# A change to a kernel

A Trainium2 kernel in raw Bass. Each change is traced through the code before it is run; then its result is given, and at the end why.

## The kernel

This version passes the check below. Parts that the changes do not touch are left out, as marked.

~~~python
from contextlib import ExitStack
import concourse.bass as bass
from concourse import mybir
F32 = mybir.dt.float32
F32R = mybir.dt.float32r
BF16 = mybir.dt.bfloat16
U8 = mybir.dt.uint8
ACT = mybir.ActivationFunctionType
ALU = mybir.AluOpType
AX = mybir.AxisListType
P = 128
B, S, D = 2, 512, 128
CTX = 154
HEADS, DH = 16, 64
PAIRS = HEADS // 2
UNITS = B * PAIRS
SCALE = DH ** -0.5
EPS = 1e-5
QT = S // P
REM = CTX - P
RW = 32
MAIN = P + S
KT = MAIN // P
KEYS = MAIN + RW
HALF = KEYS // 2
C_MAIN, C_LAT, C_REM2 = RW, RW + P, RW + MAIN
C_ALL = C_REM2 + 2 * RW
E_N, INTER = 16, 64
GROUPS, TOPK_GROUPS, TOPK = 4, 2, 4
GE = E_N // GROUPS
CH = E_N * INTER // P
W13 = (E_N + 1) * INTER
CHUNKS = [(0, c) for c in range(CH + 1)] + [(1, CH)] + [(1, c) for c in range(CH)]
NCH = CH + 1
BIG = 1e30
STU = 1 + 2 * KT
def build(nc, ctx, xt, xT, cx, mask, maskT, lngb, wqkv, wo, gate_w, gate_b, w1, w3, w2, ws2, ident, sel, own, out):
    def sb(name, shape, dt=F32):
        return ctx.enter_context(nc.sbuf_tensor(name, shape, dt))
    def sem(name):
        return ctx.enter_context(nc.semaphore(name))
# ... lines 42 to 62 left out
    QA = [sb(f"QA{u}", [P, 2, S], F32R) for u in range(2)]
    QB = [sb(f"QB{u}", [DH + 4, 2, S], F32R) for u in range(2)]
    KA = [sb(f"KA{u}", [P, 2, MAIN + P], F32R) for u in range(2)]
    KB = [sb(f"KB{u}", [DH + 4, 2, MAIN + P], F32R) for u in range(2)]
    V = [sb(f"V{u}", [P, KT, P]) for u in range(2)]
    VR = [sb(f"VR{u}", [P, P]) for u in range(2)]
    nm = sb("nm", [P, QT, 2])
    nmp = sb("nmp", [P, QT, 2, 2], BF16)
    PR = [sb(f"PR{u}", [P, KT, 2, S]) for u in range(2)]
    PRr = [sb(f"PRr{u}", [P, S]) for u in range(2)]
    SUM = [sb(f"SUM{u}", [P, 2, S]) for u in range(2)]
    oraw = sb("oraw", [P, S])
    rden = sb("rden", [P, S])
    on = sb("on", [P, S])
    gw = sb("gw", [P, E_N])
    gbias = sb("gbias", [P, E_N])
    w1s = sb("w1s", [P, W13])
    w3s = sb("w3s", [P, W13])
    w2s = sb("w2s", [P, CH + 1, D])
    sel_f = sb("sel_f", [RW + E_N, CH * P])
    sel_r = sb("sel_r", [RW + E_N, CH * P], F32R)
    low4 = sb("low4", [P, GROUPS, GROUPS])
    again = sb("again", [P, QT, E_N])
    top8 = sb("top8", [P, QT, 8])
    more = sb("more", [P, QT, E_N])
    same = sb("same", [P, QT, E_N])
    nth = sb("nth", [P, QT, E_N])
    left = sb("left", [P, QT, 1])
    x2n = sb("x2n", [P, QT, D])
    x2T = sb("x2T", [P, B, S])
    sc = sb("sc", [P, QT, E_N])
    sm_ = sb("sm_", [P, QT, E_N])
    gmx = sb("gmx", [P, QT, GROUPS])
    cmp_g = sb("cmp_g", [P, QT, GROUPS, GROUPS])
    eq_g = sb("eq_g", [P, QT, GROUPS, GROUPS])
    keep = sb("keep", [P, QT, GROUPS])
    comb = sb("comb", [P, QT, E_N])
    cparts = [sb(f"cparts{b}", [RW + E_N, S], F32R) for b in range(B)]
    sil = [sb(f"sil{u}", [P, S]) for u in range(2)]
    hT = [sb(f"hT{u}", [P, S]) for u in range(3)]
    res = sb("res", [P, B, S])
    def pb(name, banks):
        return ctx.enter_context(nc.psum_tensor(name, [P, banks * 512], F32))
    psM = pb("psM", 2)
    psJ = pb("psJ", 2)
    psT = pb("psT", 2)
    psO = pb("psO", 1)
    psX = pb("psX", 1)
    psMJ = [t[:, :].rearrange("p (a n) -> p a n", a=2) for t in (psM, psJ)]
    ld_x, ld_c, ld_s, ld_k, ld_w, ld_f = (sem(n) for n in ("ld_x", "ld_c", "ld_s", "ld_k", "ld_w", "ld_f"))
    ld_qkv, ld_wo, ld_x1, ld_m, ld_mT, ld_sel = (sem(n) for n in ("ld_qkv", "ld_wo", "ld_x1", "ld_m", "ld_mT", "ld_sel"))
    mask_ready, rsd_ready, pool_normed, sel_ready, comb_hi = (
        sem(n) for n in ("mask_ready", "rsd_ready", "pool_normed", "sel_ready", "comb_hi"))
    bias_ready, con_normed = sem("bias_ready"), sem("con_normed")
    var_ready, sd_ready, pre_pe, pre_pool = sem("var_ready"), sem("sd_ready"), sem("pre_pe"), sem("pre_pool")
    rows_normed, kv_ready, consts_ready = sem("rows_normed"), sem("kv_ready"), sem("consts_ready")
    k_done, q_done, v_done = sem("k_done"), sem("q_done"), sem("v_done")
    sm_done, mrow_done, st_done, pv_done = sem("sm_done"), sem("mrow_done"), sem("st_done"), sem("pv_done")
    den_done, wo_done = sem("den_done"), sem("wo_done")
    m_out, o_out, q_hi, k_hi, k_copied, v_out, exp_done = (
        sem(n) for n in ("m_out", "o_out", "q_hi", "k_hi", "k_copied", "v_out", "exp_done"))
    q_lo, k_lo, max_done, m_hi, m_split, rden_done, on_done, acc_done = (
        sem(n) for n in ("q_lo", "k_lo", "max_done", "m_hi", "m_split", "rden_done", "on_done", "acc_done"))
    sum_step, sum_done = sem("sum_step"), sem("sum_done")
    x2_turned, x2_back, gate_logits, comb_turned = (sem(n) for n in ("x2_turned", "x2_back", "gate_logits", "comb_turned"))
    x2_stats, x2_normed, comb_done, parts_done = (sem(n) for n in ("x2_stats", "x2_normed", "comb_done", "parts_done"))
    x2_sd, x2_ready, scores_done = sem("x2_sd"), sem("x2_ready"), sem("scores_done")
    up_done, cb_done, y_done = sem("up_done"), sem("cb_done"), sem("y_done")
    sil_done, h_part, h_done, res_done = sem("sil_done"), sem("h_part"), sem("h_done"), sem("res_done")
    stored = sem("stored")
    def turn_bank(b):
        return psM[:, 0:512] if b == 0 else psX[:, :]
    def sum_bank(b):
        return (psO, psX)[b][:, :]
    def routed(g):
        return g - sum(c == CH for _, c in CHUNKS[:g])
    def back_bank(b):
        return psM[:, 512:1024] if b == 0 else psX[:, :]
    lat = [[(x_tok[:, QT * b + t, :], P, t) for t in range(QT)] for b in range(B)]
    con = [[(c_tok[:, b, 0, :], P, QT), (c_tok[0:REM, b, 1, :], REM, QT + 1)] for b in range(B)]
    block = ctx.enter_context(nc.Block())
    PREP_POOL = 3 + 2 + 2 + 8 + 2
    PREP_MASK = PREP_POOL + 7
    TOK = B * QT
    @block.sync
    def _(sp):
        x_tiles = xt.rearrange("(t p) d -> p t d", p=P)
        sp.dma_start(x_tok[:, 0:QT, :], x_tiles[:, 0:QT, :]).then_inc(ld_x, 16)
        sp.dma_start(c_tok[:, :, 0, :], cx[:, 0:P, :].rearrange("b p d -> p b d")).then_inc(ld_c, 16)
        sp.wait_ge(pre_pool, 3)
        sp.dma_start(c_tok[0:REM, :, 1, :], cx[:, P:CTX, :].rearrange("b p d -> p b d")).then_inc(ld_c, 16)
        sp.dma_start(mrow_u8[:, :, :], mask.partition_broadcast(P)).then_inc(ld_m, 16)
        sp.dma_start(own_f[DH:DH + 4, :, :], own).then_inc(ld_k, 16)
        sp.dma_start(wq[:, :, :], wqkv[0]).then_inc(ld_qkv, 16)
        sp.dma_start(x_tok[:, QT:TOK, :], x_tiles[:, QT:TOK, :]).then_inc(ld_x1, 16)
        sp.dma_start(mcol_u8[:, 0, :], maskT[0:P, :]).then_inc(ld_mT, 16)
        for h in range(2):
            sp.dma_start(mcol_u8[RW * h:RW * h + REM, 1, :], maskT[P:CTX, :]).then_inc(ld_mT, 16)
        sp.dma_start(wop[:, :], wo[0]).then_inc(ld_wo, 16)
        sp.dma_start(acc[:, :, :], xT.rearrange("d (b s) -> d b s", b=B)).then_inc(ld_w, 16)
        sp.dma_start(sel_f[:, :], sel).then_inc(ld_sel, 16)
        sp.dma_start(gw[:, :], gate_w).then_inc(ld_f, 16)
        sp.dma_start(gbias[:, :], gate_b.partition_broadcast(P)).then_inc(ld_f, 16)
        sp.dma_start(w1s[:, :], w1).then_inc(ld_f, 16)
        sp.dma_start(w3s[:, :], w3).then_inc(ld_f, 16)
        sp.dma_start(w2s[:, 0:CH, :], w2.rearrange("(c p) d -> p c d", p=P)).then_inc(ld_f, 16)
        sp.dma_start(w2s[0:INTER, CH, :], ws2).then_inc(ld_f, 16)
        sp.wait_ge(v_done, 1)
        sp.dma_start(wq[:, :, :], wqkv[1]).then_inc(ld_qkv, 16)
        def next_weights(u, qkv_src, wo_src):
            sp.wait_ge(v_done, u + 1)
            sp.dma_start(wq[:, :, :], qkv_src).then_inc(ld_qkv, 16)
            sp.wait_ge(wo_done, u)
            sp.dma_start(wop[:, :], wo_src).then_inc(ld_wo, 16)
        def pair_of(w, p):
            return w[bass.ds(p, 1)].rearrange("o k n m -> (o k) n m") if w is wqkv else \
                w[bass.ds(p, 1)].rearrange("o k n -> (o k) n")
        with sp.Fori(1, PAIRS - 1) as p:
            next_weights(p, pair_of(wqkv, p + 1), pair_of(wo, p))
        next_weights(PAIRS - 1, wqkv[0], wo[PAIRS - 1])
        with sp.Fori(0, PAIRS - 1) as p:
            next_weights(p + PAIRS, pair_of(wqkv, p + 1), pair_of(wo, p))
        sp.wait_ge(wo_done, UNITS - 1)
# ... lines 186 to 189 left out
        sp.wait_ge(stored, 16 * B)
    @block.gpsimd
    def _(pool):
        nc.gpsimd.memset(eps[:, :], EPS).then_inc(pre_pool, 1)
        nc.gpsimd.memset(c_tok[0:RW, :, 1, :], 0.0).then_inc(pre_pool, 1)
        nc.gpsimd.memset(mcol_u8[:, :, :], 0).then_inc(pre_pool, 1)
        nc.gpsimd.memset(low4[:, :, :], 1.0).then_inc(pre_pool, 1)
        nc.gpsimd.memset(again[:, :, :], 1.0).then_inc(pre_pool, 1)
        for u in range(2):
            nc.gpsimd.memset(VR[u][:, :], 0.0).then_inc(pre_pool, 1)
        for u in range(2):
            for t, rows in ((KA[u], P), (KB[u], DH + 4)):
                nc.gpsimd.memset(t[0:rows, 0, KEYS:].bitcast(F32), 0.0).then_inc(pre_pool, 1)
                nc.gpsimd.memset(t[0:rows, 1, 0:RW].bitcast(F32), 0.0).then_inc(pre_pool, 1)
        for u in range(2):
            nc.gpsimd.memset(cparts[u][:, :].bitcast(F32), 0.0).then_inc(pre_pool, 1)
        pool.wait_ge(pre_pool, PREP_POOL)
        nc.gpsimd.memset(ones[:, :], 1.0).then_inc(pre_pool, 1)
        nc.gpsimd.memset(again[:, :, 0:1], 0.0).then_inc(pre_pool, 1)
        nc.gpsimd.affine_select(out=low4[:, :, :], in_=low4[:, :, :], compare_op=ALU.is_gt, fill=0.0, base=0,
                                pattern=[[1, GROUPS], [-1, GROUPS]], channel_multiplier=0).then_inc(pre_pool, 1)
        pool.wait_ge(ld_m, 16)
        nc.gpsimd.tensor_copy(valid[:, :, RW:], mrow_u8[:, :, 0:P]).then_inc(mask_ready, 1)
        nc.gpsimd.tensor_copy(valid[:, :, 0:REM], mrow_u8[:, :, P:]).then_inc(mask_ready, 1)
        nc.gpsimd.memset(valid[:, :, REM:RW], 0.0).then_inc(mask_ready, 1)
        pool.wait_ge(mask_ready, 3)
        nc.gpsimd.tensor_scalar(lat0[:, :, :], valid[:, :, :], -1.0, 1.0, ALU.mult, ALU.add).then_inc(mask_ready, 1)
        pool.wait_ge(ld_mT, 16 * 3)
        nc.gpsimd.tensor_scalar(kbias[:, :, :], mcol_u8[:, :, :], -1.0, BIG, ALU.add, ALU.mult).then_inc(bias_ready, 1)
        for level in range(2):
            pool.wait_ge(rsd_ready, level + 1)
            for src, rows, k in lat[1]:
                nc.gpsimd.tensor_scalar(src, src, mv[0:rows, 1, k, 0:1], sd[0:rows, 1, k:k + 1],
                                        ALU.subtract, ALU.mult).then_inc(pool_normed, 1)
        def sums(u, par):
            step = u * 5
            s, pr, rest = SUM[par], PR[par], PRr[par]
            pool.wait_ge(exp_done, u * STU + 5)
            nc.gpsimd.tensor_tensor(s[:, :, :], pr[:, 0], pr[:, 1], ALU.add).then_inc(sum_step, 1)
            for h in range(2):
                pool.wait_ge(sum_step, step + 1 + h)
                r = slice(RW * h, RW * h + REM)
                nc.gpsimd.tensor_tensor(s[r, h, :], s[r, h, :], rest[r, :], ALU.add).then_inc(sum_step, 1)
            for t in range(2, KT):
                pool.wait_ge(exp_done, u * STU + 3 + 2 * t)
                pool.wait_ge(sum_step, step + 1 + t)
                nc.gpsimd.tensor_tensor(s[:, :, :], s[:, :, :], pr[:, t], ALU.add)\
                    .then_inc(sum_step if t < KT - 1 else sum_done, 1)
        with pool.Fori(0, PAIRS) as i:
            sums(2 * i, 0)
            sums(2 * i + 1, 1)
    @block.scalar
    def _(act):
        act.wait_ge(pre_pool, 1)
        nc.scalar.activation(warm[:, :], eps[:, :], ACT.Sqrt)
        act.dma_start(idf[:, :], ident).then_inc(ld_s, 16)
        act.dma_start(gb[:, :], lngb).then_inc(ld_s, 16)
        def deviations(b, k0, k1, count):
            act.wait_ge(var_ready, count)
            nc.scalar.activation(sd[:, b, k0:k1], mv[:, b, k0:k1, 1], ACT.Sqrt, bias=eps[:, 0:1]).then_inc(sd_ready, 1)
        deviations(0, 0, QT, 1)
        deviations(0, QT, QT + 2, 2)
        deviations(0, 0, QT, 3)
        act.wait_ge(ld_s, 32)
        nc.scalar.activation(idb[:, :], idf[:, :], ACT.Copy)
        act.wait_ge(ld_k, 16)
        for u in range(2):
            for h in range(2):
                last = nc.scalar.activation(KB[u][DH:DH + 4, h, RW * h:RW * h + KEYS], own_f[DH:DH + 4, h, :], ACT.Copy)
            if u == 0:
                deviations(1, 0, QT + 2, 4)
        last.then_inc(consts_ready, 1)
        def q_high(u, nb):
            act.wait_ge(q_done, u + 1)
            for h in range(2):
                nc.scalar.activation(QA[nb][0:DH, h, :], psM[DH * h:DH * h + DH, 0:S], ACT.Copy).then_inc(q_hi, 1)
        def k_high(u, nb, h):
            if h == 0:
                act.wait_ge(k_done, u + 1)
            dst = KA[nb][0:DH, h, RW * h:RW * h + KEYS]
            src = psJ[DH * h:DH * h + DH, (RW if h == 0 else 0):][:, 0:KEYS]
            nc.scalar.activation(dst, src, ACT.Copy).then_inc(k_hi, 1)
        def q_copy(u, nb, h):
            if h == 0:
                act.wait_ge(q_hi, 2 * u + 2)
            nc.scalar.activation(QB[nb][0:DH, h, :], QA[nb][0:DH, h, :].bitcast(F32), ACT.Copy)
        def k_copy(u, nb, h):
            if h == 0:
                act.wait_ge(k_hi, 2 * u + 2)
            dst = KA[nb][DH:P, h, RW * h:RW * h + KEYS]
            src = KA[nb][0:DH, h, RW * h:RW * h + KEYS]
            last = nc.scalar.activation(dst, src.bitcast(F32), ACT.Copy)
            if h == 1:
                last.then_inc(k_copied, 1)
        def v_copy(u, nb, bank):
            act.wait_ge(v_done, u + 1)
            nc.scalar.activation(V[nb][:, :, :].rearrange("p k n -> p (k n)"), bank[:, 0:KT * P], ACT.Copy)
            for h in range(2):
                r = slice(RW * h, RW * h + REM)
                last = nc.scalar.activation(VR[nb][r, DH * h:DH * h + DH],
                                            bank[r, KT * P + DH * h:KT * P + DH * h + DH], ACT.Copy)
            last.then_inc(v_out, 1)
        def exp_tile(u, par, b, n):
            act.wait_ge(st_done, u * STU + n + 1)
            bank = (par * STU + n) % 2
            src = psT[:, bank * 512:bank * 512 + S]
            if n == 0:
                last = nc.scalar.activation(PRr[par][:, :], src, ACT.Exp, bias=kbias[:, 1, b:b + 1],
                                            scale=SCALE)
            elif n <= 2:
                last = nc.scalar.activation(PR[par][:, 0, n - 1, :], src, ACT.Exp, bias=kbias[:, 0, b:b + 1], scale=SCALE)
            else:
                last = nc.scalar.activation(PR[par][:, (n - 1) // 2, (n - 1) % 2, :], src, ACT.Exp, scale=SCALE)
            last.then_inc(exp_done, 1)
        def o_copy(u):
            act.wait_ge(pv_done, u + 1)
            nc.scalar.activation(oraw[:, :], psO[:, :], ACT.Copy).then_inc(o_out, 1)
        def unit(u, par, b, prev=True, first=False):
            other = 1 - par
            if prev:
                if not first:
                    act.wait_ge(on_done, u - 1)
                o_copy(u - 1)
            act.wait_ge(mrow_done, u + 1)
            for h in range(2):
                last = nc.scalar.activation(QB[par][DH:DH + 4, h, :], psX[DH:DH + 4, :], ACT.Copy)
            last.then_inc(m_out, 1)
            q_high(u + 1, other)
            exp_tile(u, par, b, 0)
            k_high(u + 1, other, 0)
            exp_tile(u, par, b, 1)
            k_high(u + 1, other, 1)
            exp_tile(u, par, b, 2)
            k_copy(u + 1, other, 0)
            exp_tile(u, par, b, 3)
            k_copy(u + 1, other, 1)
            exp_tile(u, par, b, 4)
            v_copy(u + 1, other, psJ)
            exp_tile(u, par, b, 5)
            exp_tile(u, par, b, 6)
            q_copy(u + 1, other, 0)
            exp_tile(u, par, b, 7)
            q_copy(u + 1, other, 1)
            exp_tile(u, par, b, 8)
            exp_tile(u, par, b, 9)
            exp_tile(u, par, b, 10)
        def token_deviations(b):
            act.wait_ge(x2_stats, b + 1)
            nc.scalar.activation(sd[:, b, 0:QT], mv[:, b, 0:QT, 1], ACT.Sqrt, bias=eps[:, 0:1]).then_inc(x2_sd, 1)
        def tokens_back(b):
            act.wait_ge(x2_back, b + 1)
            nc.scalar.activation(x2T[:, b, :], back_bank(b)[:, 0:S], ACT.Copy).then_inc(x2_ready, 1)
        def gate_exp(b):
            act.wait_ge(gate_logits, b + 1)
            nc.scalar.activation(sc[:, :, :].rearrange("p t e -> p (t e)"), turn_bank(b)[:, 0:QT * E_N], ACT.Exp,
                                 scale=-1.0).then_inc(scores_done, 1)
        def comb_high(b):
            act.wait_ge(comb_turned, b + 1)
            nc.scalar.activation(cparts[b][0:E_N, :], back_bank(b)[0:E_N, 0:S], ACT.Copy).then_inc(comb_hi, 1)
        act.wait_ge(pre_pool, PREP_POOL)
        q_high(0, 0)
        k_high(0, 0, 0)
        k_high(0, 0, 1)
        k_copy(0, 0, 0)
        k_copy(0, 0, 1)
        deviations(1, 0, QT, 5)
        v_copy(0, 0, psT)
        q_copy(0, 0, 0)
        q_copy(0, 0, 1)
        act.wait_ge(bias_ready, 1)
        nc.scalar.activation(warm[:, :], kbias[:, 0, 0:1], ACT.Exp)
        unit(0, 0, 0, prev=False)
        unit(1, 1, 0, first=True)
        unit(2, 0, 0)
        with act.Fori(1, 3) as i:
            unit(2 * i + 1, 1, 0)
            unit(2 * i + 2, 0, 0)
        unit(7, 1, 0)
        unit(8, 0, 1)
        with act.Fori(4, 7) as i:
            unit(2 * i + 1, 1, 1)
            unit(2 * i + 2, 0, 1)
        act.wait_ge(on_done, UNITS - 2)
        o_copy(UNITS - 2)
        act.wait_ge(mrow_done, UNITS)
        for h in range(2):
            last = nc.scalar.activation(QB[1][DH:DH + 4, h, :], psX[DH:DH + 4, :], ACT.Copy)
        last.then_inc(m_out, 1)
        token_deviations(0)
        exp_tile(UNITS - 1, 1, 1, 0)
# ... lines 380 to 391 left out
        comb_high(0)
        act.wait_ge(on_done, UNITS - 1)
        o_copy(UNITS - 1)
        def silu(g):
            c = CHUNKS[g][1]
            rows = P if c < CH else INTER
            act.wait_ge(up_done, g + 1)
            if g >= 2:
                act.wait_ge(h_done, g - 1)
            nc.scalar.activation(sil[g % 2][0:rows, :], psM[0:rows, (g % 2) * 512:(g % 2) * 512 + S],
                                 ACT.Silu).then_inc(sil_done, 1)
        for g in range(len(CHUNKS)):
            silu(g)
            if g == 4:
                token_deviations(1)
            elif g == 6:
                tokens_back(1)
            elif g == 7:
                gate_exp(1)
            elif g == 9:
                comb_high(1)
    @block.vector
    def _(dve):
        link = [0]
        link_sem = sem("dve_link")
        def linked(ins):
            link[0] += 1
            ins.then_inc(link_sem, 1)
            dve.wait_ge(link_sem, link[0])
        linked(nc.vector.memset(mv[:, :, :, :], 1.0))
        def stats_of(b, tiles):
            for src, rows, k in tiles:
                last = nc.vector.bn_stats(stats[0:rows, b, k, :], src)
            linked(last)
            for src, rows, k in tiles:
                last = nc.vector.bn_aggr(mv[0:rows, b, k, :], stats[0:rows, b, k, :])
            return last
        def normed(b, tiles):
            linked(nc.vector.reciprocal(sd[:, b, 0:len(tiles)], sd[:, b, 0:len(tiles)]))
            for src, rows, k in tiles:
                last = nc.vector.tensor_scalar(src, src, mv[0:rows, b, k, 0:1], sd[0:rows, b, k:k + 1],
                                               ALU.subtract, ALU.mult)
            return last
        def deviations_inverted(b, k0, k1, count):
            dve.wait_ge(sd_ready, count)
            return nc.vector.reciprocal(sd[:, b, k0:k1], sd[:, b, k0:k1])
        def centred(b, tiles):
            for src, rows, k in tiles:
                last = nc.vector.tensor_scalar(src, src, mv[0:rows, b, k, 0:1], sd[0:rows, b, k:k + 1],
                                               ALU.subtract, ALU.mult)
            return last
        def latents_turned(b, src):
            nc.vector.tensor_scalar(kvT[:, b, C_LAT:C_LAT + S], src, gb[:, 2:3], gb[:, 3:4], ALU.mult, ALU.add)\
                .then_inc(kv_ready, 1)
        def context_turned(b, src):
            cT = kvT[:, b, 0:C_LAT]
            linked(nc.vector.tensor_scalar(cT, src, gb[:, 0:1], gb[:, 1:2], ALU.mult, ALU.add))
            nc.vector.tensor_scalar(lat0[:, b, :], lat0[:, b, :], kvT[:, b, C_LAT:C_LAT + 1], None, ALU.mult)
            linked(nc.vector.tensor_tensor(cT, cT, valid[:, b, :], ALU.mult))
            linked(nc.vector.tensor_tensor(cT, cT, lat0[:, b, :], ALU.add))
            nc.vector.tensor_copy(kvT[:, b, C_REM2:].rearrange("p (a n) -> p a n", a=2),
                                  cT[:, 0:RW].unsqueeze(1).broadcast_to([P, 2, RW])).then_inc(kv_ready, 1)
# ... lines 454 to 467 left out
        dve.wait_ge(pre_pe, 2)
        latents_turned(0, psM[:, 0:S])
        deviations_inverted(1, 0, QT + 2, 4).then_inc(rsd_ready, 1)
        dve.wait_ge(mask_ready, 4)
# ... lines 472 to 475 left out
        def q_low(u, nb):
            for h in range(2):
                dve.wait_ge(q_hi, 2 * u + h + 1)
                last = nc.vector.tensor_tensor(QA[nb][DH:P, h, :], psM[DH * h:DH * h + DH, 0:S],
                                               QA[nb][0:DH, h, :].bitcast(F32), ALU.subtract)
            last.then_inc(q_lo, 1)
        def k_low(u, nb):
            for h in range(2):
                dve.wait_ge(k_hi, 2 * u + h + 1)
                cols = slice(RW * h, RW * h + KEYS)
                src = psJ[DH * h:DH * h + DH, (RW if h == 0 else 0):][:, 0:KEYS]
                last = nc.vector.tensor_tensor(KB[nb][0:DH, h, cols], src, KA[nb][0:DH, h, cols].bitcast(F32),
                                               ALU.subtract)
            last.then_inc(k_lo, 1)
        def norm_out(u):
            dve.wait_ge(den_done, u + 1)
            nc.vector.reciprocal(rden[:, :], psX[:, :]).then_inc(rden_done, 1)
            dve.wait_ge(rden_done, u + 1)
            dve.wait_ge(o_out, u + 1)
            nc.vector.tensor_tensor(on[:, :], oraw[:, :], rden[:, :], ALU.mult).then_inc(on_done, 1)
        def norm_last(k):
            dve.wait_ge(den_done, UNITS)
            dve.wait_ge(o_out, UNITS)
            half = slice(k * S // 2, (k + 1) * S // 2)
            linked(nc.vector.reciprocal(rden[:, half], psX[:, half]))
            last = nc.vector.tensor_tensor(on[:, half], oraw[:, half], rden[:, half], ALU.mult)
            if k == 1:
                last.then_inc(on_done, 1)
        def maxima(u, ns):
            for n in ns:
                dve.wait_ge(sm_done, u * 2 * QT + n + 1)
                nc.vector.tensor_reduce(nm[:, n % QT, n // QT:n // QT + 1], psMJ[n % 2][:, :, 0:HALF], AX.XY, ALU.max,
                                        negate=True).then_inc(max_done, 1)
        def split_max(u):
            dve.wait_ge(max_done, (u + 1) * 2 * QT)
            nc.vector.tensor_copy(nmp[:, :, :, 0], nm[:, :, :]).then_inc(m_hi, 1)
            dve.wait_ge(m_hi, u + 1)
            nc.vector.tensor_tensor(nmp[:, :, :, 1], nm[:, :, :], nmp[:, :, :, 0], ALU.subtract).then_inc(m_split, 1)
        def add_out(u, b):
            dve.wait_ge(wo_done, u + 1)
            nc.vector.tensor_tensor(acc[:, b, :], acc[:, b, :], psX[:, :], ALU.add).then_inc(acc_done, 1)
        def unit(u, par, pb, prev=True):
            other = 1 - par
            q_low(u + 1, other)
            k_low(u + 1, other)
            if prev:
                norm_out(u - 1)
            else:
                dve.wait_ge(pre_pe, 3)
                latents_turned(1, psX[:, 0:S])
            maxima(u + 1, range(0, 3))
            if prev:
                add_out(u - 1, pb)
            else:
                dve.wait_ge(pre_pe, 4)
                dve.wait_ge(kv_ready, 3)
                context_turned(1, psX[:, 0:RW + P])
            maxima(u + 1, range(3, 2 * QT))
            split_max(u + 1)
        def norm_tokens(b):
            token_stats(b)
            token_norm(b)
        def token_stats(b):
            dve.wait_ge(x2_turned, b + 1)
            stats_of(b, turned_tiles(b)).then_inc(x2_stats, 1)
        def turned_tiles(b):
            return [(turn_bank(b)[:, P * t:P * t + P], P, t) for t in range(QT)]
        def token_norm(b):
            dve.wait_ge(x2_sd, b + 1)
            linked(nc.vector.reciprocal(sd[:, b, 0:QT], sd[:, b, 0:QT]))
            for src, rows, k in turned_tiles(b):
                last = nc.vector.tensor_scalar(x2n[:, k, :], src, mv[:, b, k, 0:1], sd[:, b, k:k + 1],
                                               ALU.subtract, ALU.mult)
            last.then_inc(x2_normed, 1)
        q_low(0, 0)
# ... lines 551 to 557 left out
        dve.wait_ge(ld_w, 16)
        unit(0, 0, 0, prev=False)
        dve.wait_ge(ld_sel, 16)
        nc.vector.tensor_copy(sel_r[:, :], sel_f[:, :]).then_inc(sel_ready, 1)
# ... lines 562 to 571 left out
        def gate_groups(b):
            dve.wait_ge(scores_done, b + 1)
            linked(nc.vector.tensor_scalar(sc[:, :, :], sc[:, :, :], 1.0, None, ALU.add))
            linked(nc.vector.reciprocal(sc[:, :, :], sc[:, :, :]))
            linked(nc.vector.tensor_tensor(sm_[:, :, :], sc[:, :, :], gbias[:, :].unsqueeze(1).broadcast_to([P, QT, E_N]),
                                           ALU.add))
            sg = sm_[:, :, :].rearrange("p t (g e) -> p t g e", g=GROUPS)
            linked(nc.vector.tensor_reduce(gmx[:, :, :], sg, AX.X, ALU.max))
            other = gmx[:, :, :].unsqueeze(2).broadcast_to([P, QT, GROUPS, GROUPS])
            mine = gmx[:, :, :].unsqueeze(3).broadcast_to([P, QT, GROUPS, GROUPS])
            nc.vector.tensor_tensor(cmp_g[:, :, :, :], other, mine, ALU.is_gt)
            linked(nc.vector.tensor_tensor(eq_g[:, :, :, :], other, mine, ALU.is_equal))
            low = low4[:, :, :].unsqueeze(1).broadcast_to([P, QT, GROUPS, GROUPS])
            linked(nc.vector.tensor_tensor(eq_g[:, :, :, :], eq_g[:, :, :, :], low, ALU.mult))
            linked(nc.vector.tensor_tensor(cmp_g[:, :, :, :], cmp_g[:, :, :, :], eq_g[:, :, :, :], ALU.add))
            linked(nc.vector.tensor_reduce(keep[:, :, :], cmp_g[:, :, :, :], AX.X, ALU.add))
            linked(nc.vector.tensor_scalar(keep[:, :, :], keep[:, :, :], float(TOPK_GROUPS), None, ALU.is_lt))
            kb = keep[:, :, :].unsqueeze(3).broadcast_to([P, QT, GROUPS, GE])
            linked(nc.vector.tensor_tensor(sg, sg, kb, ALU.mult))
            linked(nc.vector.tensor_scalar(keep[:, :, :], keep[:, :, :], -1.0, BIG, ALU.add, ALU.mult))
            linked(nc.vector.tensor_tensor(sg, sg, kb, ALU.add))
        def gate_experts():
            for t in range(QT):
                last = nc.vector.max(top8[:, t, :], sm_[:, t, :])
            linked(last)
            fourth = top8[:, :, TOPK - 1:TOPK].broadcast_to([P, QT, E_N])
            nc.vector.tensor_tensor(more[:, :, :], sm_[:, :, :], fourth, ALU.is_gt)
            linked(nc.vector.tensor_tensor(same[:, :, :], sm_[:, :, :], fourth, ALU.is_equal))
            nc.vector.tensor_reduce(left[:, :, :], more[:, :, :], AX.X, ALU.add)
            linked(nc.vector.tensor_tensor_scan(nth[:, :, :].rearrange("p t e -> p (t e)"),
                                                again[:, :, :].rearrange("p t e -> p (t e)"),
                                                same[:, :, :].rearrange("p t e -> p (t e)"), 0.0, ALU.mult, ALU.add))
            linked(nc.vector.tensor_tensor(nth[:, :, :], nth[:, :, :], left[:, :, :].broadcast_to([P, QT, E_N]), ALU.add))
            linked(nc.vector.tensor_scalar(nth[:, :, :], nth[:, :, :], float(TOPK), None, ALU.is_le))
            linked(nc.vector.tensor_tensor(same[:, :, :], same[:, :, :], nth[:, :, :], ALU.mult))
            linked(nc.vector.tensor_tensor(more[:, :, :], more[:, :, :], same[:, :, :], ALU.add))
            nc.vector.tensor_tensor(comb[:, :, :], sc[:, :, :], more[:, :, :], ALU.mult).then_inc(comb_done, 1)
        def parts_low(b):
            dve.wait_ge(comb_hi, b + 1)
            nc.vector.tensor_tensor(cparts[b][RW:RW + E_N, :], back_bank(b)[0:E_N, 0:S],
                                    cparts[b][0:E_N, :].bitcast(F32), ALU.subtract).then_inc(parts_done, 1)
        def hidden(g):
            c = CHUNKS[g][1]
            rows = P if c < CH else INTER
            dve.wait_ge(sil_done, g + 1)
            if g >= 3:
                dve.wait_ge(y_done, g - 2)
            h3 = psJ[0:rows, (g % 2) * 512:(g % 2) * 512 + S]
            h = hT[g % 3][0:rows, :]
            if c == CH:
                nc.vector.tensor_tensor(h, sil[g % 2][0:rows, :], h3, ALU.mult).then_inc(h_done, 1)
                return
            nc.vector.tensor_tensor(h, sil[g % 2][0:rows, :], h3, ALU.mult).then_inc(h_part, 1)
            dve.wait_ge(h_part, routed(g) + 1)
            dve.wait_ge(cb_done, routed(g) + 1)
            nc.vector.tensor_tensor(h, h, psT[:, (g % 2) * 512:(g % 2) * 512 + S], ALU.mult).then_inc(h_done, 1)
        def result(b):
            dve.wait_ge(y_done, (b + 1) * NCH)
            nc.vector.tensor_tensor(res[:, b, :], acc[:, b, :], sum_bank(b), ALU.add).then_inc(res_done, 1)
        token_stats(0)
        token_norm(0)
        norm_out(UNITS - 2)
        dve.wait_ge(ld_f, 16 * 6)
        gate_groups(0)
        add_out(UNITS - 2, 1)
        gate_experts()
        parts_low(0)
        for g in range(len(CHUNKS)):
            hidden(g)
            if g == 0:
                norm_last(0)
            elif g == 1:
                norm_last(1)
            elif g == 2:
                add_out(UNITS - 1, 1)
            elif g == 3:
                token_stats(1)
            elif g == 4:
                token_norm(1)
            elif g == 6:
                gate_groups(1)
            elif g == 7:
                gate_experts()
            elif g == 8:
                parts_low(1)
            elif g == NCH + 1:
                result(0)
        result(1)
    @block.tensor
    def _(pe):
        def turn(b):
            for t in range(QT):
                last = nc.tensor.transpose(turn_bank(b)[:, P * t:P * t + P], acc[:, b, P * t:P * t + P], idf[:, :])
            last.then_inc(x2_turned, 1)
        def turn_back(b):
            pe.wait_ge(x2_normed, b + 1)
            for t in range(QT):
                last = nc.tensor.transpose(back_bank(b)[:, P * t:P * t + P], x2n[:, t, :], idf[:, :])
            last.then_inc(x2_back, 1)
        def gate(b):
            pe.wait_ge(ld_f, 16 * 6)
            pe.wait_ge(x2_ready, b + 1)
            for t in range(QT):
                last = nc.tensor.matmul(turn_bank(b)[:, E_N * t:E_N * t + E_N], x2T[:, b, P * t:P * t + P], gw[:, :],
                                        start=True, stop=True)
            last.then_inc(gate_logits, 1)
        def turn_comb(b):
            pe.wait_ge(comb_done, b + 1)
            for t in range(QT):
                last = nc.tensor.transpose(back_bank(b)[0:E_N, P * t:P * t + P], comb[:, t, :], idf[:, :])
            last.then_inc(comb_turned, 1)
        def turn_latents(b, dst):
            for t in range(QT):
                last = nc.tensor.transpose(dst[:, P * t:P * t + P], x_tok[:, QT * b + t, :], idf[:, :])
            last.then_inc(pre_pe, 1)
        def turn_context(b, dst):
            nc.tensor.transpose(dst[:, 0:RW], c_tok[0:RW, b, 1, :], idf[0:RW, 0:RW])
            nc.tensor.transpose(dst[:, RW:RW + P], c_tok[:, b, 0, :], idf[:, :]).then_inc(pre_pe, 1)
        pe.wait_ge(ld_s, 32)
        pe.wait_ge(rows_normed, 1)
        turn_context(0, psT)
        pe.wait_ge(rows_normed, 2)
        turn_latents(0, psM)
        def up(g):
            b, c = CHUNKS[g]
            rows = P if c < CH else INTER
            if g >= 2:
                pe.wait_ge(h_done, g - 1)
            for w, bank in ((w1s, psM), (w3s, psJ)):
                last = nc.tensor.matmul(bank[0:rows, (g % 2) * 512:(g % 2) * 512 + S], w[:, P * c:P * c + rows],
                                        x2T[:, b, :], start=True, stop=True)
            last.then_inc(up_done, 1)
        def spread(g):
            b, c = CHUNKS[g]
            if c < CH:
                nc.tensor.matmul(psT[:, (g % 2) * 512:(g % 2) * 512 + S], sel_r[:, P * c:P * c + P], cparts[b][:, :],
                                 start=True, stop=True).then_inc(cb_done, 1)
        def down(g):
            b, c = CHUNKS[g]
            rows = P if c < CH else INTER
            first, last = g % NCH == 0, g % NCH == NCH - 1
            pe.wait_ge(h_done, g + 1)
            nc.tensor.matmul(sum_bank(b), w2s[0:rows, c, :], hT[g % 3][0:rows, :], start=first, stop=last)\
                .then_inc(y_done, 1)
        def project_k(b):
            for lo, hi in ((0, 512), (512, C_MAIN + MAIN + RW)):
                last = nc.tensor.matmul(psJ[:, lo:hi], wq[:, 1, :], kvT[:, b, lo:hi], start=True, stop=True)
            last.then_inc(k_done, 1)
        def project_q(b):
            nc.tensor.matmul(psM[:, 0:S], wq[:, 0, :], kvT[:, b, C_LAT:C_LAT + S], start=True, stop=True)\
                .then_inc(q_done, 1)
        def project_v(u, b, bank):
            for t in range(KT):
                nc.tensor.matmul(bank[:, P * t:P * t + P], kvT[:, b, C_MAIN + P * t:C_MAIN + P * t + P], wq[:, 2, :],
                                 start=True, stop=True)
            nc.tensor.matmul(bank[0:2 * RW, MAIN:MAIN + P], kvT[:, b, C_REM2:C_REM2 + 2 * RW], wq[:, 2, :],
                             start=True, stop=True).then_inc(v_done, 1)
        def max_scores(u, par, n, first=False):
            h, t = divmod(n, QT)
            if n == 0:
                pe.wait_ge(q_lo, u + 1)
                pe.wait_ge(k_copied, u + 1)
            elif n == 1:
                if first:
                    pe.wait_ge(k_lo, 1)
# ... lines 737 to 740 left out
            for a in range(2):
                lo = RW * h + HALF * a
                last = nc.tensor.matmul((psM, psJ)[n % 2][:, 512 * a:512 * a + HALF], QA[par][:, h, P * t:P * t + P],
                                        KA[par][:, h, lo:lo + HALF], start=True, stop=True)
            last.then_inc(sm_done, 1)
        def max_rows(u):
            pe.wait_ge(m_split, u + 1)
            for t in range(QT):
                last = nc.tensor.matmul(psX[DH:DH + 4, P * t:P * t + P], nmp[:, t, :, :].rearrange("p h a -> p (h a)"),
                                        idb[:, :], start=True, stop=True)
            last.then_inc(mrow_done, 1)
        def score_tile(u, par, n):
            bank = (par * STU + n) % 2
            dst = psT[:, bank * 512:bank * 512 + S]
            if n == 0:
                pe.wait_ge(m_out, u + 1)
# ... lines 757 to 762 left out
            for j, (h, lo) in enumerate(parts):
                nc.tensor.matmul(dst, KA[par][:, h, lo:lo + P], QA[par][:, h, :], start=j == 0, stop=False)
                last = nc.tensor.matmul(dst, KB[par][:, h, lo:lo + P], QB[par][:, h, :], start=False, stop=j == len(parts) - 1)
            last.then_inc(st_done, 1)
        def weigh_values(u, par, j, prev=True):
            if j == 0:
                if prev:
                    pe.wait_ge(o_out, u)
                pe.wait_ge(v_out, u + 1)
            for h in range(2):
                cols = slice(DH * h, DH * h + DH)
                pe.wait_ge(exp_done, u * STU + (1 if j == 0 else 2 * j + h))
                if j == 0:
                    v, p = VR[par][:, cols], PRr[par][:, :]
                else:
                    v, p = V[par][:, j - 1, cols], PR[par][:, j - 1, h, :]
                last = nc.tensor.matmul(psO[cols, :], v, p, start=j == 0, stop=j == KT)
            if j == KT:
                last.then_inc(pv_done, 1)
        def denominators(u, par):
            pe.wait_ge(sum_done, u + 1)
            for h in range(2):
                last = nc.tensor.matmul(psX[DH * h:DH * h + DH, :], ones[:, :], SUM[par][:, h, :], start=True, stop=True)
            last.then_inc(den_done, 1)
        def project_out(u):
            pe.wait_ge(on_done, u + 1)
            nc.tensor.matmul(psX[:, :], wop[:, :], on[:, :], start=True, stop=True).then_inc(wo_done, 1)
        def unit(u, par, nb, prev=True, first=False):
            other = 1 - par
            pe.wait_ge(max_done, u * 2 * QT + 2 * QT - 1)
            pe.wait_ge(ld_qkv, 16 * (u + 2))
            project_q(nb)
            if not first:
                pe.wait_ge(acc_done, u - 1)
            max_rows(u)
            project_k(nb)
            score_tile(u, par, 0)
            score_tile(u, par, 1)
            if prev:
                denominators(u - 1, other)
            else:
                pe.wait_ge(pool_normed, 2 * QT)
                turn_latents(1, psX)
            score_tile(u, par, 2)
            score_tile(u, par, 3)
            weigh_values(u, par, 0, prev)
            pe.wait_ge(k_lo, u + 2)
            project_v(u + 1, nb, psJ)
            score_tile(u, par, 4)
            max_scores(u + 1, other, 0)
            score_tile(u, par, 5)
            weigh_values(u, par, 1)
            weigh_values(u, par, 2)
            score_tile(u, par, 6)
            max_scores(u + 1, other, 1)
            score_tile(u, par, 7)
            max_scores(u + 1, other, 2)
            if prev:
                pe.wait_ge(ld_wo, 16 * u)
                project_out(u - 1)
            else:
                pe.wait_ge(kv_ready, 3)
                pe.wait_ge(con_normed, 1)
                turn_context(1, psX)
            max_scores(u + 1, other, 3)
            score_tile(u, par, 8)
            max_scores(u + 1, other, 4)
            score_tile(u, par, 9)
            weigh_values(u, par, 3)
            max_scores(u + 1, other, 5)
            weigh_values(u, par, 4)
            score_tile(u, par, 10)
            max_scores(u + 1, other, 6)
            max_scores(u + 1, other, 7)
            weigh_values(u, par, 5)
# ... lines 838 to 875 left out
        for n in range(2 * QT):
            max_scores(0, 0, n, first=True)
        unit(0, 0, 0, prev=False, first=True)
        unit(1, 1, 0, first=True)
        unit(2, 0, 0)
        with pe.Fori(1, 3) as i:
# ... lines 882 to 898 left out
        for g in range(2, len(CHUNKS)):
            up(g)
            if g == NCH + 1:
                pe.wait_ge(parts_done, 2)
            spread(g)
            if g == 3:
                pe.wait_ge(ld_wo, 16 * UNITS)
                project_out(UNITS - 1)
            elif g == 4:
                pe.wait_ge(acc_done, UNITS)
                turn(1)
            elif g == 6:
                turn_back(1)
            elif g == 7:
                gate(1)
            elif g == 9:
                turn_comb(1)
            down(g - 2)
        down(len(CHUNKS) - 2)
        down(len(CHUNKS) - 1)
def kernel(x, ctx_1024, mask_BxS2_bf1, L0_xattn_gm, L0_xattn_bm, L0_xattn_gl, L0_xattn_bl, L0_xattn_Wq, L0_xattn_Wk,
# ... lines 920 to 926 left out
    def by_pair(w):
        return a(w).reshape(D, PAIRS, P)
# ... lines 929 to 934 left out
    arrays = {
# ... lines 936 to 944 left out
        "gate_b": a(L0_ffn_gate_bias),
        "w1": np.concatenate([a(L0_ffn_w1).transpose(2, 0, 1).reshape(D, E_N * INTER), a(L0_ffn_ws1).T], axis=1),
        "w3": np.concatenate([a(L0_ffn_w3).transpose(2, 0, 1).reshape(D, E_N * INTER), a(L0_ffn_ws3).T], axis=1),
        "w2": a(L0_ffn_w2).transpose(0, 2, 1).reshape(E_N * INTER, D),
# ... lines 949 to 955 left out
    aps = [nc.dram_tensor(k, v.shape, mybir.dt.from_np(v.dtype), kind="ExternalInput").ap() for k, v in arrays.items()]
    out = nc.dram_tensor("out_T", (D, B * S), F32, kind="ExternalOutput").ap()
# ... lines 958 to 962 left out
~~~

## The check

Each version is built for the chip and then run in the instruction-level simulator with its race detector on. The run must end, and the outputs must be finite and agree with the reference within bounds. A version can fail by a data race, a semaphore race, a deadlock, NaN or inf, wrong values, a read of memory that it has not written, or a refusal by the build. The simulator fills memory that was never written with NaN and refuses most reads of bytes that still belong to an earlier tile.

## Change 1, to the kernel above

~~~diff
--- before.py
+++ after.py
@@ -78,6 +78,8 @@
     gbias = sb("gbias", [P, E_N])
     w1s = sb("w1s", [P, W13])
     w3s = sb("w3s", [P, W13])
+    w13_hi = sb("w13_hi", [P, 2, W13], F32R)
+    w13_lo = sb("w13_lo", [P, 2, W13], F32R)
     w2s = sb("w2s", [P, CH + 1, D])
     sel_f = sb("sel_f", [RW + E_N, CH * P])
     sel_r = sb("sel_r", [RW + E_N, CH * P], F32R)
@@ -90,6 +92,8 @@
     left = sb("left", [P, QT, 1])
     x2n = sb("x2n", [P, QT, D])
     x2T = sb("x2T", [P, B, S])
+    x2_hi = sb("x2_hi", [P, B, S], F32R)
+    x2_lo = sb("x2_lo", [P, B, S], F32R)
     sc = sb("sc", [P, QT, E_N])
     sm_ = sb("sm_", [P, QT, E_N])
     gmx = sb("gmx", [P, QT, GROUPS])
@@ -114,6 +118,7 @@
     mask_ready, rsd_ready, pool_normed, sel_ready, comb_hi = (
         sem(n) for n in ("mask_ready", "rsd_ready", "pool_normed", "sel_ready", "comb_hi"))
     bias_ready, con_normed = sem("bias_ready"), sem("con_normed")
+    ld_w13, w13_high, w13_low, x2_low = (sem(n) for n in ("ld_w13", "w13_high", "w13_low", "x2_low"))
     var_ready, sd_ready, pre_pe, pre_pool = sem("var_ready"), sem("sd_ready"), sem("pre_pe"), sem("pre_pool")
     rows_normed, kv_ready, consts_ready = sem("rows_normed"), sem("kv_ready"), sem("consts_ready")
     k_done, q_done, v_done = sem("k_done"), sem("q_done"), sem("v_done")
@@ -158,13 +163,13 @@
         sp.dma_start(mcol_u8[:, 0, :], maskT[0:P, :]).then_inc(ld_mT, 16)
         for h in range(2):
             sp.dma_start(mcol_u8[RW * h:RW * h + REM, 1, :], maskT[P:CTX, :]).then_inc(ld_mT, 16)
+        sp.dma_start(w1s[:, :], w1).then_inc(ld_w13, 16)
+        sp.dma_start(w3s[:, :], w3).then_inc(ld_w13, 16)
         sp.dma_start(wop[:, :], wo[0]).then_inc(ld_wo, 16)
         sp.dma_start(acc[:, :, :], xT.rearrange("d (b s) -> d b s", b=B)).then_inc(ld_w, 16)
         sp.dma_start(sel_f[:, :], sel).then_inc(ld_sel, 16)
         sp.dma_start(gw[:, :], gate_w).then_inc(ld_f, 16)
         sp.dma_start(gbias[:, :], gate_b.partition_broadcast(P)).then_inc(ld_f, 16)
-        sp.dma_start(w1s[:, :], w1).then_inc(ld_f, 16)
-        sp.dma_start(w3s[:, :], w3).then_inc(ld_f, 16)
         sp.dma_start(w2s[:, 0:CH, :], w2.rearrange("(c p) d -> p c d", p=P)).then_inc(ld_f, 16)
         sp.dma_start(w2s[0:INTER, CH, :], ws2).then_inc(ld_f, 16)
         sp.wait_ge(v_done, 1)
@@ -235,6 +240,10 @@
                 pool.wait_ge(sum_step, step + 1 + t)
                 nc.gpsimd.tensor_tensor(s[:, :, :], s[:, :, :], pr[:, t], ALU.add)\
                     .then_inc(sum_step if t < KT - 1 else sum_done, 1)
+        for k, w in enumerate((w1s, w3s)):
+            pool.wait_ge(w13_high, k + 1)
+            nc.gpsimd.tensor_tensor(w13_lo[:, k, :], w[:, :], w13_hi[:, k, :].bitcast(F32), ALU.subtract)\
+                .then_inc(w13_low, 1)
         with pool.Fori(0, PAIRS) as i:
             sums(2 * i, 0)
             sums(2 * i + 1, 1)
@@ -338,6 +347,7 @@
             nc.scalar.activation(sd[:, b, 0:QT], mv[:, b, 0:QT, 1], ACT.Sqrt, bias=eps[:, 0:1]).then_inc(x2_sd, 1)
         def tokens_back(b):
             act.wait_ge(x2_back, b + 1)
+            nc.scalar.activation(x2_hi[:, b, :], back_bank(b)[:, 0:S], ACT.Copy)
             nc.scalar.activation(x2T[:, b, :], back_bank(b)[:, 0:S], ACT.Copy).then_inc(x2_ready, 1)
         def gate_exp(b):
             act.wait_ge(gate_logits, b + 1)
@@ -358,6 +368,9 @@
         q_copy(0, 0, 1)
         act.wait_ge(bias_ready, 1)
         nc.scalar.activation(warm[:, :], kbias[:, 0, 0:1], ACT.Exp)
+        act.wait_ge(ld_w13, 32)
+        for k, w in enumerate((w1s, w3s)):
+            nc.scalar.activation(w13_hi[:, k, :], w[:, :], ACT.Copy).then_inc(w13_high, 1)
         unit(0, 0, 0, prev=False)
         unit(1, 1, 0, first=True)
         unit(2, 0, 0)
@@ -606,6 +619,10 @@
             linked(nc.vector.tensor_tensor(same[:, :, :], same[:, :, :], nth[:, :, :], ALU.mult))
             linked(nc.vector.tensor_tensor(more[:, :, :], more[:, :, :], same[:, :, :], ALU.add))
             nc.vector.tensor_tensor(comb[:, :, :], sc[:, :, :], more[:, :, :], ALU.mult).then_inc(comb_done, 1)
+        def tokens_low(b):
+            dve.wait_ge(x2_ready, b + 1)
+            nc.vector.tensor_tensor(x2_lo[:, b, :], x2T[:, b, :], x2_hi[:, b, :].bitcast(F32), ALU.subtract)\
+                .then_inc(x2_low, 1)
         def parts_low(b):
             dve.wait_ge(comb_hi, b + 1)
             nc.vector.tensor_tensor(cparts[b][RW:RW + E_N, :], back_bank(b)[0:E_N, 0:S],
@@ -631,7 +648,8 @@
         token_stats(0)
         token_norm(0)
         norm_out(UNITS - 2)
-        dve.wait_ge(ld_f, 16 * 6)
+        tokens_low(0)
+        dve.wait_ge(ld_f, 16 * 4)
         gate_groups(0)
         add_out(UNITS - 2, 1)
         gate_experts()
@@ -649,10 +667,12 @@
             elif g == 4:
                 token_norm(1)
             elif g == 6:
+                tokens_low(1)
+            elif g == 7:
                 gate_groups(1)
-            elif g == 7:
+            elif g == 8:
                 gate_experts()
-            elif g == 8:
+            elif g == 9:
                 parts_low(1)
             elif g == NCH + 1:
                 result(0)
@@ -669,7 +689,7 @@
                 last = nc.tensor.transpose(back_bank(b)[:, P * t:P * t + P], x2n[:, t, :], idf[:, :])
             last.then_inc(x2_back, 1)
         def gate(b):
-            pe.wait_ge(ld_f, 16 * 6)
+            pe.wait_ge(ld_f, 16 * 4)
             pe.wait_ge(x2_ready, b + 1)
             for t in range(QT):
                 last = nc.tensor.matmul(turn_bank(b)[:, E_N * t:E_N * t + E_N], x2T[:, b, P * t:P * t + P], gw[:, :],
@@ -697,9 +717,14 @@
             rows = P if c < CH else INTER
             if g >= 2:
                 pe.wait_ge(h_done, g - 1)
-            for w, bank in ((w1s, psM), (w3s, psJ)):
-                last = nc.tensor.matmul(bank[0:rows, (g % 2) * 512:(g % 2) * 512 + S], w[:, P * c:P * c + rows],
-                                        x2T[:, b, :], start=True, stop=True)
+            if g % NCH == 0:
+                pe.wait_ge(x2_low, b + 1)
+                pe.wait_ge(w13_low, 2)
+            for k, bank in enumerate((psM, psJ)):
+                dst, cols = bank[0:rows, (g % 2) * 512:(g % 2) * 512 + S], slice(P * c, P * c + rows)
+                nc.tensor.matmul(dst, w13_hi[:, k, cols], x2_hi[:, b, :], start=True, stop=False)
+                nc.tensor.matmul(dst, w13_hi[:, k, cols], x2_lo[:, b, :], start=False, stop=False)
+                last = nc.tensor.matmul(dst, w13_lo[:, k, cols], x2_hi[:, b, :], start=False, stop=True)
             last.then_inc(up_done, 1)
         def spread(g):
             b, c = CHUNKS[g]
~~~

### Trace

1. The diff, hunk by hunk.
   - SBUF gains `w13_hi`, `w13_lo` [128,2,1088] and `x2_hi`, `x2_lo` [128,2,512], all F32R.
   - Semaphores gain `ld_w13`, `w13_high`, `w13_low`, `x2_low`.
   - SP: the `w1s` and `w3s` loads move earlier and increment `ld_w13`. `ld_f` loses two increments.
   - Pool: two subtractions into `w13_lo` before the `sums` loop.
   - ACT: a copy of `back_bank(b)` into `x2_hi`, and two copies into `w13_hi` before `unit(0)`.
   - DVE: `tokens_low(b)`, with `gate_groups(1)`, `gate_experts()` and `parts_low(1)` moved from g = 6, 7, 8 to 7, 8, 9. Its `ld_f` wait becomes 64.
   - PE: `gate` waits for `ld_f` 64. `up` waits at g = 0 and 9, then issues three F32R products per bank.

2. Does SBUF still hold everything? Growth per partition is 2·8704 + 2·4096 = 25600 bytes.
   - Printed old tensors: QA, QB 16384; KA, KB 24576; V, VR 6144; nm, nmp 64; PR, PRr, SUM 53248; oraw, rden, on 6144; gw, gbias 128; w1s, w3s 8704; w2s 4608; sel 8192; `low4` to `left` 1232; x2n, x2T 6144; gate scratch 1408; cparts 4096; sil 4096; hT 6144; res 4096. The sum is 155408.
   - Lines 42 to 62 are left out: 21 lines, and the code uses exactly 21 names not declared elsewhere. Shapes implied by use: x_tok 4096, c_tok 2048, acc 4096, kvT 5888, wq 1536, wop 512, idf 512, idb 256, gb 16, mrow_u8 308, mcol_u8 4, valid and lat0 2560, kbias 16, own_f 5376, ones 256, eps and warm 8, sd 48, mv 96, stats 288. The sum is 27920.
   - Total 155408 + 27920 + 25600 = 208928. The Trainium skill's SBUF page gives about 208 KiB usable, 212992 bytes. About 4,000 bytes remain, which also covers small alignment losses. It fits if the inferred shapes hold.

3. Load counts. `ld_w13` receives two increments of 16, and ACT waits for 32, the full total, so no partial completion can meet it. `ld_f` receives gw, gbias and two w2s pieces: 64. Both printed waits ask for 16*4. The only earlier blocking wait on SP is `pre_pool` 3, so the moved loads wait for nothing new.

4. Can the prologue stall? Pool reaches `bias_ready`, passes two `rsd_ready` levels, then waits for `w13_high` 1 and 2. ACT needs `bias_ready` 1, which Pool issues earlier, and `ld_w13` 32. ACT's fifth `deviations` needs DVE progress, but none of Pool's new results. ACT therefore reaches both copies, and Pool follows and enters `sums`. The printed `rsd_ready` increment is the first; the second is in omitted lines. No printed edge forms a cycle.

5. Who writes the weight halves before PE reads them? ACT writes `w13_hi[:, k, :]` and increments. Pool waits for k+1, reads the matching half and `w1s` or `w3s`, writes `w13_lo` and increments. PE's `pe.wait_ge(w13_low, 2)` needs both Pool completions, and each follows ACT's completion. Within Pool, the second instruction reads nothing the first wrote, so its independent cores cause no stale read. Operands are SBUF only, and all start at partition 0. The Trainium skill does not state a ban on an F32R output from GpSimd; an unwritten builder rule here is the remaining uncertainty.

6. Are the token halves ordered? `tokens_back` writes `x2_hi`, then `x2T`, and only the second increments `x2_ready`. Does that cover the first? The TensorE page of the skill calls ScalarE's queue strict FIFO, and neither copy reads the other's output, so the later increment stands for both. DVE waits `x2_ready` b+1, writes `x2_lo[:, b, :]`, and increments `x2_low`. PE waits for `x2_low` b+1. Batch 1 uses another slice, so it overwrites nothing of batch 0.

7. Does `tokens_low(0)` hold DVE too early? It comes after `norm_out(14)` and waits for `x2_ready` 1. DVE's following `gate_groups(0)` waits `scores_done` 1, whose producer `gate_exp(0)` waits for `gate(0)`, which itself waits for `x2_ready` 1. The new wait is thus already a prerequisite of the old next one. The exact place of `up(0)` is in omitted lines. It writes the psM bank that holds `gate(0)`'s logits, and the new waits need only work that precedes those logits, apart from `norm_out(14)`. That is as far as the printed lines go.

8. Batch 1 by hand. `CHUNKS` has 18 entries, and g = 9 is (1, 8).
   - g = 6: PE runs `up(6)`, `spread(6)`, `turn_back(1)`. ACT after `silu(6)` runs `tokens_back(1)`. DVE after `hidden(6)` waits for `x2_ready` 2, which needs none of its later work.
   - g = 7: PE `gate(1)` writes psX after `x2_ready` 2. `tokens_low(1)` reads SBUF, so it does not meet that psX write. ACT runs `gate_exp(1)`, and DVE after `hidden(7)` runs `gate_groups(1)`.
   - g = 8: `hidden(8)` needs `sil_done` 9 and `y_done` 6; `down(5)` was issued at g = 7. `gate_experts` raises `comb_done` to 2.
   - g = 9: PE `up(9)` needs `h_done` 8 and `x2_low` 2, both available. `turn_comb(1)` needs `comb_done` 2, which comes before `hidden(9)`. ACT runs `comb_high(1)` after `silu(9)`.
   No cycle appears, though chunk 9's work now overlaps the gate.

9. Does moving `parts_low(1)` expose psX? PE at g = 10 waits `parts_done` 2 before `spread(10)`. DVE reaches it after `hidden(9)`, which needs `sil_done` 10 and `y_done` 7, and `down(6)` was issued at g = 8. `down(9)`, the first write of the batch 1 sum into psX, comes at g = 11, after that wait. `hidden(10)` needs `cb_done` 9: `routed(10)` = 8, and `spread(10)` supplies it. `result(0)` needs `y_done` 9 from `down(8)` at g = 10. The late read closes before the bank is reused.

10. Is the accumulation right? Per bank: hi·hi with `start=True`, hi·lo, then lo·hi with `stop=True`. No other group opens in that 2 KiB bank meanwhile, because PE issues the three products of a bank back to back. For c = 8, columns 1024:1088 and rows 0:64 match the 1088-column halves. `last` is the psJ third product, and TensorE completes matmuls in order, so `up_done` covers psM too. From g = 2, the `h_done` g-1 wait protects both banks from ACT's and DVE's reads of g-2.

11. Are the values close? The high copies round to F32R, the low ones hold the residuals, and only lo·lo is dropped, which is second order. The gate still uses the F32 `x2T`, so expert choice is unaffected. All bytes of the four tensors are written before they are read.

12. Weighing: no fault was found in the printed lines. The riskiest new access is PE's read of `x2_hi` and `x2_lo`, closed by `pe.wait_ge(x2_low, b + 1)` behind DVE's `x2_ready` wait. The remaining risks are the narrow space margin, omitted waits, and Pool's F32R output. The forecast is a pass.

Verdict before the run: it passes the check (chance of passing: 86 in 100).

### Result

The version passed the check.

## Why change 1 passed

A near version failed with a data race:

~~~text
PsumBankConflict: PSUM bank conflict (core 0): PE WRITE(psX) and the earlier Activation READ(psX) both use PSUM bank 7, partitions 0-31, and nothing orders them: the earlier instruction is Activation instruction #431 and engine PE is only synchronized with Activation instructions through #430.
Prior Instruction I-907 : ACT Activation out=[dt.float32r@x2_hi_set+512:[[1024, 128], [1, 512]]] in=[dt.float32@psX_set:[[512, 128], [1, 512]], 0, 1, 0] func=ActivationFunctionType.Copy  update:S[x2_high]++1
[cut]
~~~

From that version to this one:

~~~diff
--- before.py
+++ after.py
@@ -119,5 +119,5 @@
         sem(n) for n in ("mask_ready", "rsd_ready", "pool_normed", "sel_ready", "comb_hi"))
     bias_ready, con_normed = sem("bias_ready"), sem("con_normed")
-    ld_w13, w13_high, w13_low, x2_high, x2_low = (sem(n) for n in ("ld_w13", "w13_high", "w13_low", "x2_high", "x2_low"))
+    ld_w13, w13_high, w13_low, x2_low = (sem(n) for n in ("ld_w13", "w13_high", "w13_low", "x2_low"))
     var_ready, sd_ready, pre_pe, pre_pool = sem("var_ready"), sem("sd_ready"), sem("pre_pe"), sem("pre_pool")
     rows_normed, kv_ready, consts_ready = sem("rows_normed"), sem("kv_ready"), sem("consts_ready")
@@ -348,6 +348,6 @@
         def tokens_back(b):
             act.wait_ge(x2_back, b + 1)
+            nc.scalar.activation(x2_hi[:, b, :], back_bank(b)[:, 0:S], ACT.Copy)
             nc.scalar.activation(x2T[:, b, :], back_bank(b)[:, 0:S], ACT.Copy).then_inc(x2_ready, 1)
-            nc.scalar.activation(x2_hi[:, b, :], back_bank(b)[:, 0:S], ACT.Copy).then_inc(x2_high, 1)
         def gate_exp(b):
             act.wait_ge(gate_logits, b + 1)
@@ -621,5 +621,5 @@
             nc.vector.tensor_tensor(comb[:, :, :], sc[:, :, :], more[:, :, :], ALU.mult).then_inc(comb_done, 1)
         def tokens_low(b):
-            dve.wait_ge(x2_high, b + 1)
+            dve.wait_ge(x2_ready, b + 1)
             nc.vector.tensor_tensor(x2_lo[:, b, :], x2T[:, b, :], x2_hi[:, b, :].bitcast(F32), ALU.subtract)\
                 .then_inc(x2_low, 1)
~~~

The most fragile place is the new ACT read of psX in `tokens_back(1)`. `back_bank(1)` and `turn_bank(1)` are both psX, so `gate(1)` on PE overwrites the bank that ACT reads, and its wait on ACT's work is `pe.wait_ge(x2_ready, b + 1)`. In this version the copy into `x2_hi` comes first, and the copy into `x2T` after it carries `.then_inc(x2_ready, 1)`. The Trainium skill's TensorE page calls ScalarE strict FIFO, so that one increment stands for both reads.

The near version issued the `x2_hi` copy second, with its own `x2_high` increment. The message names that read, at `x2_hi_set+512`, which is batch 1, as Activation #431, while PE is synchronized only through #430, likely the `x2T` copy. The PE write is cut from the message but is likely `gate(1)`; `turn_comb(1)` comes later behind `comb_done`.

Batch 0 does not meet this in the gate: it reads `psM[:, 512:1024]` while `gate(0)` writes `psM[:, 0:512]`, another bank. The deciding rule, that two engines' accesses to one PSUM bank and quadrant must be ordered, is in the message and on the skill's PSUM page.

The trace in hindsight. The forecast was right. Step 6 decided it: "the later increment stands for both". It applied this to the SBUF data for `x2_lo`, however, and step 8 checked `gate(1)` against `tokens_low(1)`, "reads SBUF", not against ACT's new psX read. The line that closes the real risk was therefore found without naming that risk, and step 12 ranked another access as riskiest. Step 2 rested on inferred shapes from left-out lines (208928 bytes of about 208 KiB, about 4,000 left), and steps 4 and 7 left omitted lines open. The pass settles, for this build and simulator, the space doubt and the F32R output from GpSimd of step 5; a chip run is not run.

To carry over. When a second read of a PSUM bank is added beside one whose increment releases the bank to PE, check that the increment sits on the later of the two reads in the engine's in-order queue, and test each batch's bank mapping separately.
